# A change to a kernel

A Trainium2 kernel in raw Bass. Each change is traced through the code before it is run; then its result is given, and at the end why.

## The inputs

The reference program's inputs, by name, type and shape:

~~~text
x: float32 [8, 128, 128]
cond_8: float32 [8, 8]
L0_cond_W_base: float32 [128, 128]
L0_cond_b_base: float32 [128]
L0_cond_As: float32 [8, 16, 128]
L0_cond_Bs: float32 [8, 128, 16]
L0_ffn_router_w: float32 [8, 128]
L0_ffn_w1: float32 [8, 512, 128]
L0_ffn_b1: float32 [8, 512]
L0_ffn_w2: float32 [8, 128, 512]
L0_ffn_b2: float32 [8, 128]
L1_cond_W_up: float32 [8, 256, 128]
L1_cond_b_up: float32 [8, 256]
L1_cond_W_gate: float32 [8, 256, 128]
L1_cond_b_gate: float32 [8, 256]
L1_cond_W_down: float32 [8, 128, 256]
L1_cond_b_down: float32 [8, 128]
L1_ffn_Wg: float32 [128, 8]
L1_ffn_W1: float32 [8, 128, 512]
L1_ffn_b1: float32 [8, 512]
L1_ffn_W2: float32 [8, 512, 128]
L1_ffn_b2: float32 [8, 128]
~~~

## The kernel

This version passes the check below. Parts that the changes do not touch are left out, as marked.

~~~python
from contextlib import ExitStack
import numpy as np
import concourse.bass as bass
from concourse import mybir
P = 128
T, C = 1024, 128
NC = T // P
E = 8
R = 16
F = 512
NF = F // P
# ... lines 12 to 35 stand in the diff
    _n += _w
CONSTS = _n
WU, WG, WD, BU, BG, BD = 0, H, 2 * H, 3 * H, 3 * H + 2, 3 * H + 4
CW = 3 * H + 5
def constants():
    t = np.zeros((P, CONSTS), np.float32)
    p = np.arange(P)
    def put(name, v):
        a, b = _AT[name]
        t[:, a:b] = v
    put("ident", np.eye(P))
    put("tri", p[:, None] < p[None, :])
    put("iota", p[None, :])
    put("rev", E - np.arange(E)[None, :])
    put("pcol", p[:, None])
    put("blk0", P * np.arange(E)[None, :])
    e = np.arange(E)
    put("lt", (e[None, :] < e[:, None]).reshape(1, -1))
# ... lines 54 to 64 stand in the diff
        def sem(name):
            return ctx.enter_context(nc.semaphore(name))
        rows0 = nc.dram_tensor("rows0", (T, C), F32).ap()
        rows1 = nc.dram_tensor("rows1", (T, ROW), F32).ap()
        picked = nc.dram_tensor("picked", (K * T, C), F32).ap()
        bank = [ctx.enter_context(nc.psum_tensor(f"bank{i}", [P, 512], F32)) for i in range(8)]
        xT_sb = sb("xT_sb", [P, T])
        x_sb = sb("x_sb", [P, NC, C])
# ... lines 73 to 79 left out
        w1_sb = sb("w1_sb", [P, E * F])
        b1_sb = sb("b1_sb", [P, E * F])
        w2_sb = sb("w2_sb", [P, E * NF * C])
        b2_sb = sb("b2_sb", [P, E * C])
        cw_sb = sb("cw_sb", [P, NC, CW])
        gw_sb = sb("gw_sb", [P, E])
        v1_sb = sb("v1_sb", [P, E, F])
        c1_sb = sb("c1_sb", [P, E * NF])
# ... lines 88 to 95 stand in the diff
        tri = sb("tri", [P, P], BF16)
        iota = sb("iota", [P, P], BF16)
        ones = sb("ones", [P, P], BF16)
        cr2 = sb("cr2", [P, NC])
        hs = sb("hs", [P, T])
        cT = sb("cT", [P, T])
        c_tok = sb("c_tok", [P, NC, C])
# ... lines 103 to 105 left out
        top = sb("top", [P, K, NC])
        mr = sb("mr", [P, NC])
        sel = sb("sel", [P, K, NC, E])
# ... lines 109 to 111 left out
        before = sb("before", [P, E, E])
        cblk = sb("cblk", [P, E])
        cinc = sb("cinc", [P, E])
        base = sb("base", [P, E])
        pos = sb("pos", [P, NC, E])
        psel = sb("psel", [P, K, NC, E])
        posk = sb("posk", [P, K * NC], I32)
        blk = sb("blk", [P, K * NC], I32)
        loc = sb("loc", [P, K * NC], I32)
        slot1h = sb("slot1h", [P, K * NC, P], BF16)
        blk1h = sb("blk1h", [P, K * NC, NBP], BF16)
        blkv = sb("blkv", [P, K * NC, 2, NBP], BF16)
        idxf = sb("idxf", [P, NBP])
        sidx = sb("sidx", [P, NBP], I32)
        gidx = sb("gidx", [P, NBP], I32)
# ... lines 127 to 132 stand in the diff
        dif2 = sb("dif2", [P, NC])
# ... lines 134 to 162 stand in the diff
        pg_ = sb("pg_", [P, NC, E])
        pos1 = sb("pos1", [P, NC, E])
        posi = sb("posi", [P, NC * E], I32)
        half = sb("half", [P, NC * E], I32)
        loc1 = sb("loc1", [P, NC * E], I32)
        one1 = slot1h[:].rearrange("p (r c) s -> p r c s", r=2)
        hlf1h = sb("hlf1h", [P, NC * E, NH], BF16)
        hlfv = sb("hlfv", [P, NC, E, 2, NH], BF16)
        idx1 = sb("idx1", [P, E * NH], I32)
        xg = sb("xg", [P, E * NH, ROW])
        xgT = sb("xgT", [P, 2, CAP])
        h1T = b1_sb[:, K * NC * C:].rearrange("p (r f s) -> p r f s", r=2, f=NF)
        yb = sb("yb", [P, 2, NH, C])
# ... lines 176 to 182 stand in the diff
        lora_h, lora_s, proj, cT_ready, logits = (sem(n) for n in (
            "lora_h", "lora_s", "proj", "cT_ready", "logits"))
        c_turned, c_tok_ready, rows0_written = sem("c_turned"), sem("c_tok_ready"), sem("rows0_written")
# ... lines 186 to 195 stand in the diff
            "d_turned", "row_ready", "logits1", "tanh_ready", "sc_ready", "rows1_written", "out_init"))
        cmp_ready, counted, gteq_ready, prefix1, onehot1, slots1, idx1_ready = (sem(n) for n in (
            "cmp_ready", "counted", "gteq_ready", "prefix1", "onehot1", "slots1", "idx1_ready"))
        gathered1 = [sem(f"gathered1_{e}") for e in range(E)]
# ... lines 200 to 206 stand in the diff
            def load(dst, src, s):
                sp.dma_start(dst, src).then_inc(s, 16)
            load(xT_sb[:], xT, in_cond)
            load(a_sb[:], lora_a, in_cond)
            load(wb_sb[:], w_base, in_cond)
            load(b_sb[:], lora_b, in_cond)
            load(bb_sb[:], b_base, in_cond)
            load(cr_sb[:], cond_rep, in_cond)
# ... lines 215 to 243 stand in the diff
            sp.wait_ge(sc_ready, 1)
# ... lines 245 to 285 stand in the diff
            ident = const("ident")
            pe.wait_ge(in_cond, 16 * N_COND)
            for g in range(2):
                pe.matmul(bank[g][:], a_sb[:], xT_sb[:, 512 * g:512 * g + 512], start=True, stop=True).then_inc(lora_h, 1)
# ... lines 290 to 294 left out
            pe.wait_ge(in_const, 16 * N_CONST)
            for c in range(NC):
                if c % 4 == 0:
                    pe.wait_ge(cT_ready, c // 4 + 1)
                mm = pe.matmul(bank[4][:, E * c:E * c + E], cT[:, P * c:P * c + P], rt_sb[:], start=True, stop=True)
            mm.then_inc(logits, 1)
            for c in range(NC):
                mm = pe.transpose(bank[5 + c // 4][:, P * (c % 4):P * (c % 4) + P], cT[:, P * c:P * c + P], ident)
                if c % 4 == 3:
                    mm.then_inc(c_turned, 1)
# ... lines 305 to 310 left out
            def totals(out_ap, m, width):
                for c in range(NC):
                    mm = pe.matmul(out_ap, ones[:], m[:, c * width:(c + 1) * width], start=(c == 0), stop=(c == NC - 1))
                return mm
# ... lines 315 to 318 left out
            for i in range(K * NC):
                if i % NC == 0:
                    pe.wait_ge(onehots, i // NC + 1)
                mm = pe.matmul(bank[1][:, 0:2 * NBP], slot1h[:, i], blkv[:, i].rearrange("p v b -> p (v b)"),
# ... lines 323 to 372 stand in the diff
                if b >= 2:
                    pe.wait_ge(x1T_ready, b - 1)
                pe.transpose(bank[b % 2][:, 0:P], x1[:, b], ident).then_inc(x1_turned, 1)
            def up_gate(b):
# ... lines 377 to 379 left out
                for m in range(4):
                    mm = pe.matmul(bank[2 + b % 2][:, P * m:P * m + P], cw_sb[:, b, P * m:P * m + P], x1T[:, b % 2],
                                   start=True, stop=True)
                mm.then_inc(upgate, 1)
            def down1(b):
# ... lines 385 to 387 left out
                for h in range(2):
                    mm = pe.matmul(bank[4 + b % 2][:, 0:P], cw_sb[:, b, WD + P * h:WD + P * h + P],
                                   hid[:, b % 2, h], start=(h == 0), stop=(h == 1))
                mm.then_inc(down, 1)
            def turn_d(b):
                pe.wait_ge(dT_ready, b + 1)
                if b >= 1:
                    pe.wait_ge(row_ready, b)
# ... lines 396 to 402 stand in the diff
                if 0 <= b - 1 < NC:
                    up_gate(b - 1)
                if 0 <= b - 2 < NC:
                    down1(b - 2)
# ... lines 407 to 413 stand in the diff
                mm.then_inc(counted, 1)
            pe.wait_ge(gteq_ready, 1)
            running_counts(bank[2][:, 0:NC * E], gteq[:, 0], E)
            running_counts(bank[3][:, 0:NC * E], gteq[:, 1], E)
# ... lines 418 to 427 stand in the diff
                pe.wait_ge(gathered1[e], 16 * NH)
                if e >= 1:
                    pe.wait_ge(xgT_ready, e)
                for h in range(NH):
                    mm = pe.transpose(bank[0][:, P * h:P * h + P], xg[:, e * NH + h, 0:C], ident)
                mm.then_inc(xg_turned, 1)
            def up1(e):
                pe.wait_ge(xgT_ready, e + 1)
                for f in range(NF):
# ... lines 437 to 439 left out
                    mm = pe.matmul(bank[2 + g][:, CAP * (f % 2):CAP * (f % 2) + CAP], v1_sb[:, e, P * f:P * f + P],
                                   xgT[:, e % 2], start=True, stop=True)
                    if f % 2 == 1:
                        mm.then_inc(h1_ready, 1)
            def down_e(e):
                pe.wait_ge(h1T_ready, 4 * (e + 1))
                if e >= 2:
                    pe.wait_ge(y1_ready, e - 1)
                for h in range(NH):
                    for f in range(NF):
# ... lines 450 to 464 stand in the diff
                    down_e(e - 1)
        @block.scalar
        def _(act):
            for g in range(2):
                act.wait_ge(proj, g + 1)
                act.activation(cT[:, 512 * g:512 * g + 512], bank[2 + g][:], ACT.Identity, bias=bb_sb[:]).then_inc(cT_ready, 1)
            for g in range(2):
                act.wait_ge(c_turned, g + 1)
                act.activation(c_tok[:, 4 * g:4 * g + 4].rearrange("p c d -> p (c d)"), bank[5 + g][:], ACT.Copy).then_inc(c_tok_ready, 1)
# ... lines 474 to 502 stand in the diff
                    act.wait_ge(upgate, b - 1)
                act.activation(x1T[:, b % 2], bank[b % 2][:, 0:P], ACT.Copy).then_inc(x1T_ready, 1)
            def silu(b):
# ... lines 506 to 508 left out
                for h in range(2):
                    ins = act.activation(su[:, b % 2, h], bank[2 + b % 2][:, P * h:P * h + P], ACT.Silu,
                                         bias=cw_sb[:, b, BU + h:BU + h + 1])
                ins.then_inc(silu_ready, 1)
            def take_d(b):
                act.wait_ge(down, b + 1)
                act.activation(dT[:, P * b:P * b + P], bank[4 + b % 2][:, 0:P], ACT.Identity,
                               bias=cw_sb[:, b, BD:BD + 1]).then_inc(dT_ready, 1)
            def take_row(b):
                act.wait_ge(d_turned, b + 1)
                act.activation(row[:, b, 0:C], bank[6][:, 0:P], ACT.Copy).then_inc(row_ready, 1)
# ... lines 520 to 530 left out
            def take_xg(e):
# ... lines 532 to 534 left out
                act.activation(xgT[:, e % 2], bank[0][:, 0:CAP], ACT.Copy).then_inc(xgT_ready, 1)
            def gelu(e):
                if e >= 2:
                    act.wait_ge(y1_sent, e - 1)
                for f in range(NF):
                    if f % 2 == 0:
                        act.wait_ge(h1_ready, 2 * e + f // 2 + 1)
                    act.activation(h1T[:, e % 2, f], bank[2 + 2 * (e % 2) + f // 2][:, CAP * (f % 2):CAP * (f % 2) + CAP],
                                   ACT.Gelu, bias=c1_sb[:, e * NF + f:e * NF + f + 1]).then_inc(h1T_ready, 1)
# ... lines 544 to 549 left out
        def _(v):
            done = [0]
            def link(ins):
                done[0] = done[0] + 1
                ins.then_inc(dve, 1)
                v.wait_ge(dve, done[0])
            def bc(ap, dim, n):
                return ap.unsqueeze(dim).to_broadcast([*ap.shape[:dim], n, *ap.shape[dim:]])
            def int_sum(out_ap, in_ap):
                with nc.allow_low_precision(reason="integers, exact in float32"):
                    return v.tensor_reduce(out_ap, in_ap, AX.X, ALU.add)
            link(v.memset(ones[:], 1.0))
            v.wait_ge(in_cond, 16 * N_COND)
            link(v.tensor_scalar(cr2[:], cr_sb[:], LORA_SCALE, None, ALU.mult))
            for g in range(2):
                v.wait_ge(lora_h, g + 1)
                v.tensor_tensor(hs[:, 512 * g:512 * g + 512].rearrange("p (c t) -> p c t", t=P),
                                bank[g][:].rearrange("p (c t) -> p c t", t=P),
                                bc(cr2[:, 4 * g:4 * g + 4], 2, P), ALU.mult).then_inc(lora_s, 1)
            v.wait_ge(in_const, 16 * N_CONST)
# ... lines 570 to 575 left out
            v.tensor_scalar(cexp[:], cmax[:], -1.0, float(E), ALU.mult, ALU.add).then_inc(cexp_ready, 1)
            v.wait_ge(logits, 1)
            link(v.tensor_copy(lg[:].rearrange("p c e -> p (c e)"), bank[4][:, 0:NC * E]))
            for k in range(K):
# ... lines 580 to 585 left out
                if k == 0:
                    link(v.scalar_tensor_tensor(lg2[:], sel[:, 0], NEG, lg[:], ALU.mult, ALU.add))
            v.tensor_tensor(mask[:], sel[:, 0], sel[:, 1], ALU.add).then_inc(mask_ready, 1)
            v.tensor_tensor(dif2[:], top[:, 1], top[:, 0], ALU.subtract)
            v.tensor_tensor(shifted[:], lg[:], bc(top[:, 0], 2, E), ALU.subtract).then_inc(shift_ready, 1)
            v.wait_ge(prefix, 1)
            link(v.tensor_tensor(nbig[:], bc(bank[0][:, 0:E], 2, E), bc(const("blk0"), 1, E), ALU.is_gt))
            link(v.tensor_reduce(nblk[:], nbig[:], AX.X, ALU.add))
            link(v.tensor_tensor(before[:], bc(nblk[:], 1, E), const("lt").rearrange("p (a b) -> p a b", b=E), ALU.mult))
            link(v.tensor_reduce(cblk[:], before[:], AX.X, ALU.add))
            v.tensor_scalar(base[:], cblk[:], float(P), None, ALU.mult)
            link(v.tensor_tensor(cinc[:], cblk[:], nblk[:], ALU.add))
            link(v.tensor_tensor(pos[:], bank[7][:, 0:NC * E].rearrange("p (c e) -> p c e", e=E), bc(base[:], 1, NC), ALU.add))
            for k in range(K):
                ins = v.tensor_tensor(psel[:, k], sel[:, k], pos[:], ALU.mult)
            link(ins)
            link(int_sum(posk[:], psel[:].rearrange("p k c e -> p (k c) e")))
            v.tensor_scalar(blk[:], posk[:], 7, None, ALU.logical_shift_right)
            link(v.tensor_scalar(loc[:], posk[:], P - 1, None, ALU.bitwise_and))
            link(v.tensor_tensor(blk1h[:], bc(iota[:, 0:NBP], 1, K * NC), bc(blk[:], 2, NBP), ALU.is_equal))
            v.tensor_scalar(blkv[:, :, 0], blk1h[:], const("pcol"), None, ALU.mult)
            v.tensor_tensor(blkv[:, :, 1], blk1h[:], bc(const("dval"), 2, NBP), ALU.mult)
            for i in range(K * NC):
                ins = v.tensor_scalar(slot1h[:, i], iota[:], loc[:, i:i + 1], None, ALU.is_equal)
                if i % NC == NC - 1:
# ... lines 611 to 658 stand in the diff
                v.wait_ge(silu_ready, b + 1)
                if b >= 2:
                    v.wait_ge(down, b - 1)
                for h in range(2):
                    ins = v.scalar_tensor_tensor(hid[:, b % 2, h], bank[2 + b % 2][:, P * (2 + h):P * (3 + h)],
                                                 cw_sb[:, b, BG + h:BG + h + 1], su[:, b % 2, h], ALU.add, ALU.mult)
                ins.then_inc(hid_ready, 1)
# ... lines 666 to 690 stand in the diff
            link(v.tensor_tensor(pg_[:], bank[2][:, 0:NC * E].rearrange("p (c e) -> p c e", e=E), gt, ALU.mult))
            link(v.tensor_tensor(pe_[:], bank[3][:, 0:NC * E].rearrange("p (c e) -> p c e", e=E), bc(ngt[:], 1, NC), ALU.add))
            link(v.tensor_tensor(pe_[:], pe_[:], at, ALU.mult))
            link(v.tensor_tensor(pos1[:], pg_[:], pe_[:], ALU.add))
            link(v.tensor_tensor(pg_[:], gt, at, ALU.add))
            link(v.tensor_scalar(pg_[:], pg_[:], -float(T), float(T), ALU.mult, ALU.add))
            link(v.tensor_tensor(posi[:].rearrange("p (c e) -> p c e", e=E), pos1[:], pg_[:], ALU.add))
            v.tensor_scalar(half[:], posi[:], 7, None, ALU.logical_shift_right)
            link(v.tensor_scalar(loc1[:], posi[:], P - 1, None, ALU.bitwise_and))
            link(v.tensor_tensor(hlf1h[:], bc(iota[:, 0:NH], 1, NC * E), bc(half[:], 2, NH), ALU.is_equal))
            v.tensor_scalar(hlfv[:, :, :, 0].rearrange("p c e h -> p (c e) h"), hlf1h[:], const("pcol"), None, ALU.mult)
            v.tensor_tensor(hlfv[:, :, :, 1].rearrange("p c e h -> p c e h"), hlf1h[:].rearrange("p (c e) h -> p c e h", e=E),
                            bc(bc(const("cval"), 2, E), 3, NH), ALU.mult)
            def place(e):
                if e >= 2:
                    v.wait_ge(slots1, e - 1)
                for c in range(NC):
                    ins = v.tensor_scalar(one1[:, e % 2, c], iota[:], loc1[:, c * E + e:c * E + e + 1], None, ALU.is_equal)
                ins.then_inc(onehot1, 1)
# ... lines 710 to 740 stand in the diff
        a(L1_cond_W_up).transpose(0, 2, 1), a(L1_cond_W_gate).transpose(0, 2, 1),
        a(L1_cond_W_down).transpose(0, 2, 1).reshape(E, 2, P, C).transpose(0, 2, 1, 3).reshape(E, P, 2 * C),
        a(L1_cond_b_up).reshape(E, 2, P).transpose(0, 2, 1), a(L1_cond_b_gate).reshape(E, 2, P).transpose(0, 2, 1),
        a(L1_cond_b_down).reshape(E, P, 1)], axis=2)
    laid_out = {
        "xT": xf.T,
        "x": xf,
        "lora_a": a(L0_cond_As).reshape(E * R, C).T,
        "lora_b": a(L0_cond_Bs).transpose(0, 2, 1).reshape(E * R, C),
        "w_base": a(L0_cond_W_base).T,
        "b_base": a(L0_cond_b_base).reshape(C, 1),
        "cond_rep": np.repeat(a(cond_8).T, R, axis=0),
        "cond_row": a(cond_8).reshape(1, NC * E),
        "router": a(L0_ffn_router_w).T,
        "w1": a(L0_ffn_w1).transpose(2, 0, 1).reshape(C, E * F),
        "b1": a(L0_ffn_b1).reshape(1, E * F),
        "w2": a(L0_ffn_w2).transpose(2, 0, 1).reshape(NF, P, E, C).transpose(1, 2, 0, 3).reshape(P, E * NF * C),
        "b2": a(L0_ffn_b2).reshape(1, E * C),
        "cond_w": cond_w,
        "gate_w": a(L1_ffn_Wg),
        "v1": a(L1_ffn_W1).transpose(1, 0, 2).reshape(C, E * F),
        "c1": a(L1_ffn_b1).reshape(E, NF, P).transpose(2, 0, 1).reshape(P, E * NF),
# ... lines 763 to 770 stand in the diff
    for name, v in laid_out.items():
        v = np.ascontiguousarray(v)
        arrays[f"in_{name}"] = v
        args.append(nc.dram_tensor(f"in_{name}", v.shape, mybir.dt.from_np(v.dtype), kind="ExternalInput").ap())
    args.append(nc.dram_tensor("out_x", (T, C), F32, kind="ExternalOutput").ap())
    adaln_moe(nc, *args)
    r = _run(nc, [arrays], core_ids=[0])
    return r.results[0]["out_x"].reshape(NC, P, C)
~~~

## The check

Each version is built for the chip and then run in the instruction-level simulator with its race detector on. The run must end, and the outputs must be finite and agree with the reference within bounds. A version can fail by a data race, a semaphore race, a deadlock, NaN or inf, wrong values, a read of memory that it has not written, or a refusal by the build. The simulator fills memory that was never written with NaN and refuses most reads of bytes that still belong to an earlier tile.

## Change 1, to the kernel above

~~~diff
--- before.py
+++ after.py
@@ -12,24 +12,27 @@
 H = 256
 K = 2
 LORA_SCALE = 32.0 / R
+RING = 4
 NB = K * T // P + E - 1
-NBP = NB + 1
+MIN_GROUPS = K * T // P // RING
+MAX_GROUPS = -(-NB // RING)
+NBP = MAX_GROUPS * RING
 CAP = 256
 NH = CAP // P
 PAD = 4096
 ROW = C + E
-DIGIT = 3
-STEPS = 30 // DIGIT
-NJ = 2 ** DIGIT - 1
+NJ = 8
+STEPS = 9
 NEG = -3.0e38
 F32 = mybir.dt.float32
 BF16 = mybir.dt.bfloat16
 I32 = mybir.dt.int32
+U32 = mybir.dt.uint32
 ALU = mybir.AluOpType
 ACT = mybir.ActivationFunctionType
 AX = mybir.AxisListType
 _WIDTHS = [("ident", P), ("tri", P), ("iota", P), ("rev", E), ("pcol", 1), ("blk0", E), ("lt", E * E),
-           ("dval", K * NC), ("cval", NC)]
+           ("dval", K * NC), ("cval", NC), ("digits", STEPS * NJ)]
 _AT, _n = {}, 0
 for _name, _w in _WIDTHS:
     _AT[_name] = (_n, _n + _w)
@@ -54,11 +57,10 @@
     k, c = np.meshgrid(np.arange(K), np.arange(NC), indexing="ij")
     put("dval", (P * c + T * k - PAD).reshape(1, -1))
     put("cval", P * np.arange(NC)[None, :])
-    shifts = DIGIT * np.arange(STEPS - 1, -1, -1)
-    digits = (np.arange(1, NJ + 1)[None, :] << shifts[:, None]).astype(np.int32)
-    return t, digits.reshape(1, -1), (2.0 ** shifts).astype(np.float32).reshape(1, -1)
+    put("digits", (np.arange(NJ)[None, :] * 0.5 / NJ ** np.arange(STEPS)[:, None]).reshape(1, -1))
+    return t
 def adaln_moe(nc, xT, x, lora_a, lora_b, w_base, b_base, cond_rep, cond_row, router, w1, b1, w2, b2,
-              cond_w, gate_w, v1, c1, v2, c2b, consts, digits, powers, out):
+              cond_w, gate_w, v1, c1, v2, c2b, consts, out):
     with ExitStack() as ctx:
         def sb(name, shape, dt=F32):
             return ctx.enter_context(nc.sbuf_tensor(name, shape, dt))
@@ -88,8 +90,9 @@
         v2_sb = sb("v2_sb", [P, E, NF, C])
         c2b_sb = sb("c2b_sb", [P, E, C])
         cst = sb("cst", [P, CONSTS])
-        dig_sb = sb("dig_sb", [P, STEPS * NJ], I32)
-        pow_sb = sb("pow_sb", [P, STEPS])
+        b1_row = v1_sb[0:1].rearrange("p e f -> p (e f)")
+        b2_row = v2_sb[0:1, 0:2].rearrange("p e f c -> p (e f c)")
+        c2b_row = v2_sb[0:1, 2:4].rearrange("p e f c -> p (e f c)")
         def const(name):
             a, b = _AT[name]
             return cst[:, a:b]
@@ -127,6 +130,8 @@
         bexp = sb("bexp", [1, NBP, E])
         bexf = sb("bexf", [1, NBP])
         bexi = sb("bexi", [1, NBP], I32)
+        nall = sb("nall", [1, 1], I32)
+        more = sb("more", [1, 1], I32)
         shifted = sb("shifted", [P, NC, E])
         expd = sb("expd", [P, NC, E])
         zsum = sb("zsum", [P, NC])
@@ -134,29 +139,28 @@
         wt = sb("wt", [P, K, NC])
         den = sb("den", [P, NC])
         den2 = sb("den2", [P, NC])
-        xs = sb("xs", [P, 2, C])
+        xs = sb("xs", [P, RING, C])
         xsT = sb("xsT", [P, 2, P])
         hb = sb("hb", [P, 2, F])
         hT = sb("hT", [P, 2, F])
         y0 = sb("y0", [P, NBP, C])
         got = b1_sb[:, 0:K * NC * C].rearrange("p (k c d) -> p k c d", k=K, c=NC)
         xa = hs[:].rearrange("p (c d) -> p c d", c=NC)
-        x1 = sb("x1", [P, NC, C])
+        x1 = c_tok
         carg = sb("carg", [1, NC, E])
         cmax = sb("cmax", [1, NC])
         cexp = sb("cexp", [1, NC], I32)
         x1T = sb("x1T", [P, 2, P])
         su = sb("su", [P, 2, 2, P])
         hid = sb("hid", [P, 2, 2, P])
-        dT = sb("dT", [P, T])
+        dT = cT
         row = sb("row", [P, NC, ROW])
         th = sb("th", [P, NC, E])
         sc = sb("sc", [P, NC, E])
-        tau = sb("tau", [P, E], I32)
-        thr = sb("thr", [P, E, NJ], I32)
-        cmp_ = sb("cmp", [P, NC, E * NJ], BF16)
-        flag = sb("flag", [P, E, NJ])
-        inc = sb("inc", [P, E], I32)
+        tau = sb("tau", [P, E])
+        thr = sb("thr", [P, NJ, E])
+        cmp_ = sb("cmp", [P, NC, NJ * E], BF16)
+        reach = sb("reach", [P, NJ, E])
         gteq = sb("gteq", [P, 2, NC * E], BF16)
         ngt = sb("ngt", [P, E])
         pe_ = sb("pe_", [P, NC, E])
@@ -176,7 +180,7 @@
         y1 = sb("y1", [P, 2, NH, C])
         in_cond, in_const, in_w1, in_w2, in_x, in_cw = (sem(n) for n in (
             "in_cond", "in_const", "in_w1", "in_w2", "in_x", "in_cw"))
-        in_gw, in_v = sem("in_gw"), sem("in_v")
+        in_gw, in_v, in_rows, spread = sem("in_gw"), sem("in_v"), sem("in_rows"), sem("spread")
         dve = sem("dve_steps")
         consts_ready = sem("consts_ready")
         cexp_ready = sem("cexp_ready")
@@ -186,10 +190,11 @@
         mask_ready, prefix, onehots, slots = (sem(n) for n in ("mask_ready", "prefix", "onehots", "slots"))
         idx_ready, bexp_ready, shift_ready, exp_ready = (sem(n) for n in (
             "idx_ready", "bexp_ready", "shift_ready", "exp_ready"))
-        gathered = [sem("gathered_even"), sem("gathered_odd")]
-        x_turned, xsT_ready, h_ready, hb_ready, h_turned, hT_ready, y_ready, y_kept, scattered, got_in = (
+        gathered = [sem(f"gathered_{q}") for q in range(RING)]
+        x_turned, xsT_ready, h_ready, hb_ready, h_turned, hT_ready, y_ready, y_kept, scattered, xa_ready = (
             sem(n) for n in ("x_turned", "xsT_ready", "h_ready", "hb_ready", "h_turned", "hT_ready",
-                             "y_ready", "y_kept", "scattered", "got_in"))
+                             "y_ready", "y_kept", "scattered", "xa_ready"))
+        got_in = [sem(f"got_in_{h}") for h in range(2)]
         x1_ready, x1_turned, x1T_ready, upgate, silu_ready, hid_ready, down, dT_ready = (sem(n) for n in (
             "x1_ready", "x1_turned", "x1T_ready", "upgate", "silu_ready", "hid_ready", "down", "dT_ready"))
         d_turned, row_ready, logits1, tanh_ready, sc_ready, rows1_written, out_init = (sem(n) for n in (
@@ -200,7 +205,20 @@
         added = [sem(f"added_{e}") for e in range(E)]
         xg_turned, xgT_ready, h1_ready, h1T_ready, y1_ready, y1_kept, y1_sent = (sem(n) for n in (
             "xg_turned", "xgT_ready", "h1_ready", "h1T_ready", "y1_ready", "y1_kept", "y1_sent"))
-        N_COND, N_CONST, N_V = 6, 3, 4
+        N_COND, N_CONST = 6, 3
+        AHEAD = 3
+        def run_blocks(eng, groups, stages):
+            def step(k, q, first, last=0):
+                for i, stage in enumerate(stages):
+                    if stage and first >= i >= last:
+                        stage(k - i, (q - i) % RING, first - i)
+            for k in range(RING):
+                step(k, k, k)
+            with eng.Fori(1, groups) as g:
+                for q in range(RING):
+                    step(RING * g + q, q, NBP)
+            for j in range(len(stages) - 1):
+                step(groups * RING + j, j, NBP, last=j + 1)
         block = ctx.enter_context(nc.Block())
         @block.sync
         def _(sp):
@@ -215,29 +233,36 @@
             load(cst[:], consts, in_const)
             load(rt_sb[:], router, in_const)
             load(crow[:].rearrange("o b e -> o (b e)"), cond_row, in_const)
+            load(b1_row, b1, in_rows)
+            load(b2_row, b2, in_rows)
+            load(c2b_row, c2b, in_rows)
             load(w1_sb[:], w1, in_w1)
-            load(b1_sb[:], b1.to_broadcast((P, E * F)), in_w1)
             load(w2_sb[:], w2, in_w2)
-            load(b2_sb[:], b2.to_broadcast((P, E * C)), in_w2)
-            load(x_sb[:], x.rearrange("(c p) d -> p c d", p=P), in_x)
-            load(dig_sb[:], digits.to_broadcast((P, STEPS * NJ)), in_x)
-            load(pow_sb[:], powers.to_broadcast((P, STEPS)), in_x)
+            def load_cond(b):
+                e = sp.value_load(cexp[0:1, b:b + 1], min_val=0, max_val=E - 1)
+                load(cw_sb[:, b], cond_w[bass.ds(e, 1)].rearrange("o p w -> (o p) w"), in_cw)
+            sp.wait_ge(cexp_ready, 1)
+            load_cond(0)
             for g in range(2):
                 sp.wait_ge(c_tok_ready, g + 1)
                 load(rows0.rearrange("(c p) d -> p c d", p=P)[:, 4 * g:4 * g + 4], c_tok[:, 4 * g:4 * g + 4],
                      rows0_written)
-            sp.wait_ge(cexp_ready, 1)
-            for b in range(NC):
-                e = sp.value_load(cexp[0:1, b:b + 1], min_val=0, max_val=E - 1)
-                load(cw_sb[:, b], cond_w[bass.ds(e, 1)].rearrange("o p w -> (o p) w"), in_cw)
+            for b in range(1, NC):
+                load_cond(b)
             load(gw_sb[:], gate_w, in_gw)
-            load(v1_sb[:].rearrange("p e f -> p (e f)"), v1, in_v)
-            load(c1_sb[:], c1, in_v)
-            load(v2_sb[:].rearrange("p e f c -> p (e f c)"), v2, in_v)
-            load(c2b_sb[:].rearrange("p e c -> p (e c)"), c2b.to_broadcast((P, E * C)), in_v)
-            sp.wait_ge(scattered, 16 * NB)
-            for k in range(K):
-                load(got[:, k], picked.rearrange("(k c p) d -> k p c d", p=P, k=K)[k], got_in)
+            load(c1_sb[:], c1, in_gw)
+            load(x_sb[:], x.rearrange("(c p) d -> p c d", p=P), in_x)
+            sp.wait_ge(spread, 3)
+            for e in range(0, E):
+                sp.wait_ge(x_turned, e + 2)
+                load(v1_sb[:, e], v1[:, e * F:(e + 1) * F], in_v)
+                load(v2_sb[:, e].rearrange("p f c -> p (f c)"), v2[:, e * NF * C:(e + 1) * NF * C], in_v)
+            groups = sp.value_load(more[0:1, 0:1], min_val=0, max_val=MAX_GROUPS - MIN_GROUPS) + MIN_GROUPS
+            sp.wait_ge(scattered, groups * (16 * RING))
+            for h in range(2):
+                for k in range(K):
+                    load(got[:, k, 4 * h:4 * h + 4],
+                         picked.rearrange("(k c p) d -> k p c d", p=P, k=K)[k, :, 4 * h:4 * h + 4], got_in[h])
             sp.wait_ge(x1_ready, NC)
             load(out.rearrange("(c p) d -> p c d", p=P), x1[:], out_init)
             sp.wait_ge(row_ready, NC)
@@ -245,41 +270,67 @@
             load(rows1.rearrange("(c p) d -> p c d", p=P), row[:], rows1_written)
         @block.gpsimd
         def _(pool):
+            pool.wait_ge(in_rows, 48)
+            pool.partition_broadcast(b1_sb[:], b1_row).then_inc(spread, 1)
+            pool.partition_broadcast(b2_sb[:], b2_row).then_inc(spread, 1)
+            pool.partition_broadcast(c2b_sb[:].rearrange("p e c -> p (e c)"), c2b_row).then_inc(spread, 1)
             pool.wait_ge(idx_ready, 1)
             pool.wait_ge(rows0_written, 32)
+            groups = pool.value_load(more[0:1, 0:1], min_val=0, max_val=MAX_GROUPS - MIN_GROUPS) + MIN_GROUPS
+            def rows_at(idx, i):
+                return bass.IndirectOffsetOnAxis(ap=idx[:, i:i + 1].bitcast(U32), axis=0)
+            def gather(b):
+                if b >= RING:
+                    pool.wait_ge(x_turned, b - RING + 1)
+                pool.indirect_dma_start(out=xs[:, b % RING], out_offset=None, in_=rows0,
+                                        in_offset=rows_at(gidx, b)).then_inc(gathered[b % RING], 16)
             def scatter(b):
                 pool.wait_ge(y_kept, b + 1)
-                pool.indirect_dma_start(out=picked, out_offset=bass.IndirectOffsetOnAxis(ap=sidx[:, b:b + 1].bitcast(mybir.dt.uint32), axis=0),
-                                        in_=y0[:, b], in_offset=None, bounds_check=K * T - 1,
-                                        oob_is_err=False).then_inc(scattered, 16)
+                pool.indirect_dma_start(out=picked, out_offset=rows_at(sidx, b), in_=y0[:, b], in_offset=None,
+                                        bounds_check=K * T - 1, oob_is_err=False).then_inc(scattered, 16)
             LAG = 6
-            for b in range(NB + LAG):
-                if b < NB:
-                    if b >= 2:
-                        pool.wait_ge(x_turned, b - 1)
-                    pool.indirect_dma_start(out=xs[:, b % 2], out_offset=None, in_=rows0,
-                                            in_offset=bass.IndirectOffsetOnAxis(ap=gidx[:, b:b + 1].bitcast(mybir.dt.uint32), axis=0)
-                                            ).then_inc(gathered[b % 2], 16)
-                if b >= LAG:
-                    scatter(b - LAG)
-            pool.wait_ge(rows1_written, 16)
-            for e in range(E):
+            def move_group(g):
+                for b in range(RING * g, RING * g + RING):
+                    gather(b)
+                    if b >= LAG:
+                        scatter(b - LAG)
+            def move_rest(g):
+                def last():
+                    for b in range(RING * g - LAG, RING * g):
+                        scatter(b)
+                if g == MAX_GROUPS:
+                    last()
+                    return
+                with pool.If(groups > g):
+                    move_group(g)
+                    move_rest(g + 1)
+                with pool.Else():
+                    last()
+            for g in range(MIN_GROUPS):
+                move_group(g)
+            move_rest(MIN_GROUPS)
+            def gather1(e):
                 pool.wait_ge(idx1_ready, e + 1)
                 for h in range(NH):
                     i = e * NH + h
                     pool.indirect_dma_start(out=xg[:, i], out_offset=None, in_=rows1,
-                                            in_offset=bass.IndirectOffsetOnAxis(ap=idx1[:, i:i + 1].bitcast(mybir.dt.uint32), axis=0)
-                                            ).then_inc(gathered1[e], 16)
-            pool.wait_ge(out_init, 16)
-            for e in range(E):
+                                            in_offset=rows_at(idx1, i)).then_inc(gathered1[e], 16)
+            def add(e):
                 pool.wait_ge(y1_kept, e + 1)
                 if e:
                     pool.wait_ge(added[e - 1], 16 * NH)
                 for h in range(NH):
                     i = e * NH + h
-                    pool.indirect_dma_start(out=out, out_offset=bass.IndirectOffsetOnAxis(ap=idx1[:, i:i + 1].bitcast(mybir.dt.uint32), axis=0),
-                                            in_=y1[:, e % 2, h], in_offset=None,
-                                            compute_op=ALU.add).then_inc(added[e], 16)
+                    pool.indirect_dma_start(out=out, out_offset=rows_at(idx1, i), in_=y1[:, e % 2, h],
+                                            in_offset=None, compute_op=ALU.add).then_inc(added[e], 16)
+            pool.wait_ge(rows1_written, 16)
+            for e in range(AHEAD + 2):
+                gather1(e)
+            pool.wait_ge(out_init, 16)
+            for e in range(E):
+                add(e)
+                if e + AHEAD + 2 < E:
+                    gather1(e + AHEAD + 2)
             pool.wait_ge(added[E - 1], 16 * NH)
         @block.tensor
         def _(pe):
@@ -323,50 +374,38 @@
                                start=(i == 0), stop=(i == K * NC - 1))
             mm.then_inc(slots, 1)
             pe.wait_ge(bexp_ready, 1)
-            pe.wait_ge(in_w1, 32)
-            pe.wait_ge(in_w2, 32)
-            def turn_x(k, q):
-                pe.wait_ge(gathered[q], 16 * (k // 2 + 1) if isinstance(k, int) else (k - q) * 8 + 16)
-                pe.transpose(bank[q][:, 0:P], xs[:, q], ident).then_inc(x_turned, 1)
-            def up(k, q, guard=True):
+            groups = pe.value_load(more[0:1, 0:1], min_val=0, max_val=MAX_GROUPS - MIN_GROUPS) + MIN_GROUPS
+            pe.wait_ge(in_w1, 16)
+            pe.wait_ge(in_w2, 16)
+            def turn_x(k, q, n):
+                pe.wait_ge(gathered[q], (k - q) * (16 // RING) + 16)
+                if n >= 2:
+                    pe.wait_ge(xsT_ready, k - 1)
+                pe.transpose(bank[q % 2][:, 0:P], xs[:, q], ident).then_inc(x_turned, 1)
+            def up(k, q, n):
                 e = pe.value_load(bexi[0:1, bass.ds(k, 1)], min_val=0, max_val=E - 1)
                 pe.wait_ge(xsT_ready, k + 1)
-                if guard:
+                if n >= 2:
                     pe.wait_ge(hb_ready, k - 1)
-                pe.matmul(bank[2 + q][:], xsT[:, q], w1_sb[:, bass.ds(e * F, F)], start=True, stop=True).then_inc(h_ready, 1)
-            def turn_h(k, q, guard=True):
+                pe.matmul(bank[2 + q % 2][:], xsT[:, q % 2], w1_sb[:, bass.ds(e * F, F)], start=True,
+                          stop=True).then_inc(h_ready, 1)
+            def turn_h(k, q, n):
                 pe.wait_ge(hb_ready, k + 1)
-                if guard:
+                if n >= 2:
                     pe.wait_ge(hT_ready, k - 1)
                 for f in range(NF):
-                    mm = pe.transpose(bank[4 + q][:, P * f:P * f + P], hb[:, q, P * f:P * f + P], ident)
+                    mm = pe.transpose(bank[4 + q % 2][:, P * f:P * f + P], hb[:, q % 2, P * f:P * f + P], ident)
                 mm.then_inc(h_turned, 1)
-            def down0(k, q, guard=True):
+            def down0(k, q, n):
                 e = pe.value_load(bexi[0:1, bass.ds(k, 1)], min_val=0, max_val=E - 1)
                 pe.wait_ge(hT_ready, k + 1)
-                if guard:
+                if n >= 2:
                     pe.wait_ge(y_kept, k - 1)
                 for f in range(NF):
-                    mm = pe.matmul(bank[6 + q][:, 0:C], hT[:, q, P * f:P * f + P],
+                    mm = pe.matmul(bank[6 + q % 2][:, 0:C], hT[:, q % 2, P * f:P * f + P],
                                    w2_sb[:, bass.ds(e * (NF * C) + f * C, C)], start=(f == 0), stop=(f == NF - 1))
                 mm.then_inc(y_ready, 1)
-            def step(k, q, n=None):
-                n = k if n is None else n
-                if n + 1 < NB:
-                    turn_x(k + 1, 1 - q)
-                if 0 <= n < NB:
-                    up(k, q, n >= 2)
-                if 0 <= n - 1 < NB:
-                    turn_h(k - 1, 1 - q, n - 1 >= 2)
-                if 0 <= n - 2 < NB:
-                    down0(k - 2, q, n - 2 >= 2)
-            for k in range(-1, 4):
-                step(k, k % 2)
-            with pe.Fori(2, (NB - 1) // 2) as i:
-                step(2 * i, 0, 4)
-                step(2 * i + 1, 1, 4)
-            for k in range(NB - 1, NB + 2):
-                step(k, k % 2)
+            run_blocks(pe, groups, [turn_x, up, turn_h, down0])
             pe.wait_ge(in_cw, 16 * NC)
             def turn_x1(b):
                 pe.wait_ge(x1_ready, b + 1)
@@ -396,7 +435,7 @@
                 pe.transpose(bank[6][:, 0:P], dT[:, P * b:P * b + P], ident).then_inc(d_turned, 1)
                 mm = pe.matmul(bank[7][:, E * b:E * b + E], dT[:, P * b:P * b + P], gw_sb[:], start=True, stop=True)
                 return mm
-            pe.wait_ge(in_gw, 16)
+            pe.wait_ge(in_gw, 32)
             for b in range(NC + 3):
                 if b < NC:
                     turn_x1(b)
@@ -407,7 +446,7 @@
                 if 0 <= b - 3 < NC:
                     mm = turn_d(b - 3)
             mm.then_inc(logits1, 1)
-            with pe.Fori(0, STEPS) as s:
+            for s in range(STEPS):
                 pe.wait_ge(cmp_ready, s + 1)
                 for c in range(NC):
                     mm = pe.matmul(bank[0][:, 0:E * NJ], ones[:], cmp_[:, c], start=(c == 0), stop=(c == NC - 1))
@@ -418,10 +457,10 @@
             totals(bank[4][:, 0:E], gteq[:, 0], E).then_inc(prefix1, 1)
             def find_slots(e):
                 pe.wait_ge(onehot1, e + 1)
-                if e >= 2:
-                    pe.wait_ge(idx1_ready, e - 1)
+                if e:
+                    pe.wait_ge(idx1_ready, e)
                 for c in range(NC):
-                    mm = pe.matmul(bank[(1, 5)[e % 2]][:, 0:2 * NH], one1[:, e % 2, c],
+                    mm = pe.matmul(bank[1][:, 0:2 * NH], one1[:, e % 2, c],
                                    hlfv[:, c, e].rearrange("p v h -> p (v h)"), start=(c == 0), stop=(c == NC - 1))
                 mm.then_inc(slots1, 1)
             def turn_xg(e):
@@ -450,15 +489,15 @@
                         mm = pe.matmul(bank[6 + e % 2][:, C * h:C * h + C], h1T[:, e % 2, f, P * h:P * h + P],
                                        v2_sb[:, e, f], start=(f == 0), stop=(f == NF - 1))
                 mm.then_inc(y1_sent, 1)
-            pe.wait_ge(in_v, 16 * N_V)
-            for e in range(E):
+            pe.wait_ge(in_v, 16 * 2 * E)
+            for e in range(AHEAD):
                 find_slots(e)
             turn_xg(0)
             for e in range(E + 1):
-                if e == 1:
-                    pe.wait_ge(idx1_ready, E)
                 if e < E:
                     up1(e)
+                if e + AHEAD < E:
+                    find_slots(e + AHEAD)
                 if e + 1 < E:
                     turn_xg(e + 1)
                 if e >= 1:
@@ -474,29 +513,19 @@
             act.wait_ge(shift_ready, 1)
             act.activation(expd[:], shifted[:], ACT.Exp).then_inc(exp_ready, 1)
             act.activation(den[:], dif2[:], ACT.Exp).then_inc(exp_ready, 1)
-            def take_x(k, q, guard=True):
+            def take_x(k, q, n):
                 act.wait_ge(x_turned, k + 1)
-                if guard:
+                if n >= 2:
                     act.wait_ge(h_ready, k - 1)
-                act.activation(xsT[:, q], bank[q][:, 0:P], ACT.Copy).then_inc(xsT_ready, 1)
-            def take_h(k, q, guard=True):
+                act.activation(xsT[:, q % 2], bank[q % 2][:, 0:P], ACT.Copy).then_inc(xsT_ready, 1)
+            def take_h(k, q, n):
                 act.wait_ge(h_turned, k + 1)
-                if guard:
+                if n >= 2:
                     act.wait_ge(y_ready, k - 1)
-                act.activation(hT[:, q], bank[4 + q][:], ACT.Relu).then_inc(hT_ready, 1)
-            def step(k, q, n=None):
-                n = k if n is None else n
-                if n + 1 < NB:
-                    take_x(k + 1, 1 - q, n + 1 >= 2)
-                if 0 <= n - 1 < NB:
-                    take_h(k - 1, 1 - q, n - 1 >= 2)
-            for k in range(-1, 4):
-                step(k, k % 2)
-            with act.Fori(2, (NB - 1) // 2) as i:
-                step(2 * i, 0, 4)
-                step(2 * i + 1, 1, 4)
-            for k in range(NB - 1, NB + 1):
-                step(k, k % 2)
+                act.activation(hT[:, q % 2], bank[4 + q % 2][:], ACT.Relu).then_inc(hT_ready, 1)
+            act.wait_ge(bexp_ready, 1)
+            groups = act.value_load(more[0:1, 0:1], min_val=0, max_val=MAX_GROUPS - MIN_GROUPS) + MIN_GROUPS
+            run_blocks(act, groups, [take_x, None, take_h])
             def take_x1(b):
                 act.wait_ge(x1_turned, b + 1)
                 if b >= 2:
@@ -611,48 +640,43 @@
                     ins.then_inc(onehots, 1)
             link(v.tensor_tensor(bexp[:], bc(cinc[0:1], 1, NBP), bc(iota[0:1, 0:NBP], 2, E), ALU.is_le))
             link(v.tensor_reduce(bexf[:], bexp[:], AX.X, ALU.add))
+            link(v.tensor_scalar(nall[:], cinc[0:1, E - 1:E], float(RING - 1 - RING * MIN_GROUPS), None, ALU.add))
+            link(v.tensor_scalar(more[:], nall[:], 2, None, ALU.logical_shift_right))
             v.tensor_scalar(bexi[:], bexf[:], float(E - 1), None, ALU.min).then_inc(bexp_ready, 1)
             v.wait_ge(slots, 1)
             link(v.tensor_reduce(idxf[:], bank[1][:, 0:2 * NBP].rearrange("p (v b) -> p b v", v=2), AX.X, ALU.add))
             link(v.tensor_scalar(sidx[:], idxf[:], float(PAD), None, ALU.add))
             v.tensor_scalar(gidx[:], sidx[:], T - 1, None, ALU.bitwise_and).then_inc(idx_ready, 1)
-            v.wait_ge(in_w1, 32)
-            v.wait_ge(in_w2, 32)
-            def add_b1(k, q, guard=True):
+            v.wait_ge(spread, 3)
+            def add_b1(k, q, n):
                 e = v.value_load(bexi[0:1, bass.ds(k, 1)], min_val=0, max_val=E - 1)
                 v.wait_ge(h_ready, k + 1)
-                if guard:
+                if n >= 2:
                     v.wait_ge(h_turned, k - 1)
-                v.tensor_tensor(hb[:, q], bank[2 + q][:], b1_sb[:, bass.ds(e * F, F)], ALU.add).then_inc(hb_ready, 1)
-            def add_b2(k, q):
+                v.tensor_tensor(hb[:, q % 2], bank[2 + q % 2][:], b1_sb[:, bass.ds(e * F, F)], ALU.add).then_inc(hb_ready, 1)
+            def add_b2(k, q, n):
                 e = v.value_load(bexi[0:1, bass.ds(k, 1)], min_val=0, max_val=E - 1)
                 v.wait_ge(y_ready, k + 1)
-                v.tensor_tensor(y0[:, bass.ds(k, 1)].rearrange("p o c -> p (o c)"), bank[6 + q][:, 0:C],
+                v.tensor_tensor(y0[:, bass.ds(k, 1)].rearrange("p o c -> p (o c)"), bank[6 + q % 2][:, 0:C],
                                 b2_sb[:, bass.ds(e * C, C)], ALU.add).then_inc(y_kept, 1)
-            def step(k, q, n=None):
-                n = k if n is None else n
-                if 0 <= n < NB:
-                    add_b1(k, q, n >= 2)
-                if 0 <= n - 2 < NB:
-                    add_b2(k - 2, q)
             v.wait_ge(bexp_ready, 1)
-            for k in range(0, 4):
-                step(k, k % 2)
-            with v.Fori(2, (NB - 1) // 2) as i:
-                step(2 * i, 0, 4)
-                step(2 * i + 1, 1, 4)
-            for k in range(NB - 1, NB + 2):
-                step(k, k % 2)
+            groups = v.value_load(more[0:1, 0:1], min_val=0, max_val=MAX_GROUPS - MIN_GROUPS) + MIN_GROUPS
+            run_blocks(v, groups, [None, add_b1, None, add_b2])
             v.wait_ge(exp_ready, 2)
             link(v.tensor_reduce(zsum[:], expd[:], AX.X, ALU.add))
             link(v.scalar_tensor_tensor(den2[:], zsum[:], 1e-9, den[:], ALU.mult, ALU.add))
             link(v.tensor_scalar(den2[:], den2[:], 1.0, None, ALU.add))
             link(v.reciprocal(wt[:, 0], den2[:]))
             link(v.tensor_tensor(wt[:, 1], wt[:, 0], den[:], ALU.mult))
-            v.wait_ge(in_x, 48)
-            v.wait_ge(got_in, 32)
+            v.wait_ge(in_x, 16)
+            def add_first(c):
+                v.wait_ge(got_in[c // 4], 32)
+                v.scalar_tensor_tensor(xa[:, c], got[:, 0, c], wt[:, 0, c:c + 1], x_sb[:, c], ALU.mult, ALU.add).then_inc(xa_ready, 1)
+            add_first(0)
             for c in range(NC):
-                link(v.scalar_tensor_tensor(xa[:, c], got[:, 0, c], wt[:, 0, c:c + 1], x_sb[:, c], ALU.mult, ALU.add))
+                if c + 1 < NC:
+                    add_first(c + 1)
+                v.wait_ge(xa_ready, c + 1)
                 v.scalar_tensor_tensor(x1[:, c], got[:, 1, c], wt[:, 1, c:c + 1], xa[:, c], ALU.mult, ALU.add).then_inc(x1_ready, 1)
             v.wait_ge(in_cw, 16 * NC)
             for b in range(NC):
@@ -666,25 +690,20 @@
             v.wait_ge(tanh_ready, 1)
             link(v.tensor_scalar(sc[:], th[:], 1.0, 0.5, ALU.add, ALU.mult))
             v.tensor_copy(row[:, :, C:ROW], sc[:]).then_inc(sc_ready, 1)
-            link(v.memset(tau[:], 0))
-            first = done[0]
-            PER = 4
-            with v.Fori(0, STEPS) as s:
-                done[0] = first + s * PER
-                link(v.tensor_tensor(thr[:], bc(tau[:], 2, NJ), bc(dig_sb[:, bass.ds(s * NJ, NJ)], 1, E), ALU.bitwise_or))
-                v.tensor_tensor(cmp_[:].rearrange("p c (e j) -> p c e j", j=NJ), bc(sc[:], 3, NJ),
-                                bc(thr[:].bitcast(F32), 1, NC), ALU.is_ge).then_inc(cmp_ready, 1)
+            link(v.memset(tau[:], 0.0))
+            for s in range(STEPS):
+                digit = const("digits")[:, NJ * s:NJ * s + NJ]
+                link(v.tensor_tensor(thr[:], bc(tau[:], 1, NJ), bc(digit, 2, E), ALU.add))
+                v.tensor_tensor(cmp_[:].rearrange("p c (j e) -> p c j e", j=NJ), bc(sc[:], 2, NJ),
+                                bc(thr[:], 1, NC), ALU.is_ge).then_inc(cmp_ready, 1)
                 v.wait_ge(counted, s + 1)
-                link(v.tensor_scalar(flag[:].rearrange("p e j -> p (e j)"), bank[0][:, 0:E * NJ], float(CAP),
-                                     pow_sb[:, bass.ds(s, 1)], ALU.is_ge, ALU.mult))
-                link(int_sum(inc[:], flag[:]))
-                link(v.tensor_tensor(tau[:], tau[:], inc[:], ALU.bitwise_or))
-            done[0] = first + STEPS * PER
-            tauf = tau[:].bitcast(F32)
+                link(v.scalar_tensor_tensor(reach[:], bank[0][:, 0:E * NJ].rearrange("p (j e) -> p j e", j=NJ), float(CAP),
+                                            thr[:], ALU.is_ge, ALU.mult))
+                link(v.tensor_reduce(tau[:], reach[:].rearrange("p j e -> p e j"), AX.X, ALU.max))
             gt = gteq[:, 0].rearrange("p (c e) -> p c e", e=E)
             at = gteq[:, 1].rearrange("p (c e) -> p c e", e=E)
-            v.tensor_tensor(gt, sc[:], bc(tauf, 1, NC), ALU.is_gt)
-            ins = v.tensor_tensor(at, sc[:], bc(tauf, 1, NC), ALU.is_equal)
+            v.tensor_tensor(gt, sc[:], bc(tau[:], 1, NC), ALU.is_gt)
+            ins = v.tensor_tensor(at, sc[:], bc(tau[:], 1, NC), ALU.is_equal)
             ins.then_inc(gteq_ready, 1)
             v.wait_ge(prefix1, 1)
             v.tensor_copy(ngt[:], bank[4][:, 0:E])
@@ -710,31 +729,32 @@
             def index(e):
                 v.wait_ge(slots1, e + 1)
                 int_sum(idx1[:, NH * e:NH * e + NH],
-                        bank[(1, 5)[e % 2]][:, 0:2 * NH].rearrange("p (v h) -> p h v", v=2)).then_inc(idx1_ready, 1)
-            for e in range(E + 1):
-                if e < E:
-                    place(e)
-                if e:
-                    index(e - 1)
-            v.wait_ge(in_v, 16 * N_V)
-            for e in range(E):
+                        bank[1][:, 0:2 * NH].rearrange("p (v h) -> p h v", v=2)).then_inc(idx1_ready, 1)
+            def score(e):
                 v.wait_ge(y1_sent, e + 1)
                 if e >= 2:
                     v.wait_ge(added[e - 2], 16 * NH)
-                ins = v.tensor_tensor(yb[:, e % 2], bank[6 + e % 2][:, 0:NH * C].rearrange("p (h c) -> p h c", c=C),
-                                      bc(c2b_sb[:, e], 1, NH), ALU.add)
-                ins.then_inc(y1_ready, 1)
+                v.tensor_tensor(yb[:, e % 2], bank[6 + e % 2][:, 0:NH * C].rearrange("p (h c) -> p h c", c=C),
+                                bc(c2b_sb[:, e], 1, NH), ALU.add).then_inc(y1_ready, 1)
                 v.wait_ge(y1_ready, e + 1)
                 for h in range(NH):
                     ins = v.tensor_scalar(y1[:, e % 2, h], yb[:, e % 2, h], xg[:, e * NH + h, C + e:C + e + 1], None, ALU.mult)
                 ins.then_inc(y1_kept, 1)
+            place(0)
+            for e in range(E + AHEAD + 1):
+                if e + 1 < E:
+                    place(e + 1)
+                if e < E:
+                    index(e)
+                if 0 <= e - AHEAD - 1 < E:
+                    score(e - AHEAD - 1)
 def kernel(x, cond_8, L0_cond_W_base, L0_cond_b_base, L0_cond_As, L0_cond_Bs, L0_ffn_router_w, L0_ffn_w1,
            L0_ffn_b1, L0_ffn_w2, L0_ffn_b2, L1_cond_W_up, L1_cond_b_up, L1_cond_W_gate, L1_cond_b_gate,
            L1_cond_W_down, L1_cond_b_down, L1_ffn_Wg, L1_ffn_W1, L1_ffn_b1, L1_ffn_W2, L1_ffn_b2):
     import concourse.bacc as _bacc
     from concourse.bass_utils import run_bass_kernel_spmd as _run
     a = np.asarray
-    table, digits, powers = constants()
+    table = constants()
     xf = a(x).reshape(T, C)
     parts = (P, E, F // P, C)
     cond_w = np.concatenate([
@@ -763,8 +783,6 @@
         "v2": a(L1_ffn_W2).reshape(E, NF, P, C).transpose(2, 0, 1, 3).reshape(P, E * NF * C),
         "c2b": a(L1_ffn_b2).reshape(1, E * C),
         "consts": table,
-        "digits": digits,
-        "powers": powers,
     }
     nc = _bacc.Bacc("TRN2", target_bir_lowering=False, num_devices=1)
     arrays, args = {}, []
~~~

### Trace

1. The hunks, in order.
 - Constants: RING=4, NB=23, MIN_GROUPS=4, MAX_GROUPS=6, NBP=24 (as before). NJ=8, STEPS=9, and a `digits` column group of 72.
 - `adaln_moe` loses `digits` and `powers`.
 - `b1_row`, `b2_row`, `c2b_row` alias partition 0 of `v1_sb` and `v2_sb`.
 - New `nall`, `more`; `xs` has 4 slots; `x1 = c_tok`, `dT = cT`; `tau`, `thr`, `reach` are float.
 - Semaphores: `in_rows`, `spread`, four `gathered`, two `got_in`, `xa_ready`.
 - `run_blocks` replaces the three step loops on PE, ACT and DVE.
 - SP: row loads, reordered loads, per-expert `v1`/`v2`, a run-time `scattered` wait, split `got`.
 - Pool: `partition_broadcast`, ring gathers, nested If/Else, gathers interleaved with adds.
 - PE: guards, the unrolled `counted` loop, `find_slots` on bank 1 only, running ahead.
 - DVE: group count, `add_first`, float radix search, place/index/score pipeline.
 - `laid_out` drops two entries.

2. Load counts. `in_const` still gets cst, rt and crow: N_CONST=3. `in_rows` gets three loads, wait 48. `in_w1` and `in_w2` get one each, waits 16. `in_gw` gets gate_w and c1, wait 32. `in_x` gets one, wait 16. `in_v` gets 2 per expert, wait 16\*2\*8=256. All agree. The argument order after the removals ends `c2b, consts, out`, matching `laid_out`.

3. Row aliases. `b1_row` is 4096 floats of `v1_sb`; `b2_row` is 2\*4\*128=1024 of `v2_sb`; `c2b_row` is the next 1024. Could an expert's weights overwrite a row before it is spread? `sp.wait_ge(spread, 3)` precedes the first `v1_sb` and `v2_sb` loads, and each broadcast carries its own increment. DVE reads `b1_sb`, `b2_sb` and later `c2b_sb` after its own `v.wait_ge(spread, 3)`. The three Pool instructions have disjoint outputs and none reads another's output, so the Trainium skill's GPSIMD warning about consecutive Pool instructions has no hold. Its SBUF operands are legal for Pool. The Trainium skill does not say more about this instruction's limits.

4. `c1_sb` moved to `in_gw`. ACT reads it in `gelu` after `h1_ready`, from PE work after `pe.wait_ge(in_gw, 32)`. Closed.

5. Group count. `nall` = total - 13, `more` = that shifted right by 2. Total 16 gives 3>>2=0, so 4 groups; 17 gives 1, so 5 groups; 23 gives 10>>2=2, so 6. The total is at least 16, so no negative shift. Both writes are linked before `bexp_ready`. PE, ACT and DVE wait on that; Pool waits on the later `idx_ready`; SP waits on `x_turned` 9, which PE makes after `bexp_ready`. All `value_load`s are ordered.

6. `run_blocks` on PE. Prologue k=0: turn_x(0). k=3: turn_x(3), up(2), turn_h(1), down0(0). Loop g=1..groups-1 (the old `Fori(2, 11)` followed by k=22 shows an exclusive end). With 4 groups the last trip is k=12..15. The epilogue has j=0 with stages 1..3 at k=16 (up(15), turn_h(14), down0(13)), j=1 with turn_h(15), down0(14), and j=2 with down0(15). ACT's list of three gives take_h(14) and take_h(15); DVE gives add_b1(15), add_b2(13), (14), (15). Every stage runs 16 times. At 6 groups the top index is 23, inside NBP.

7. Guards take n=first-i. In the prologue up(2) has n=2 and waits `hb_ready` 1. In the loop n is at least 21. For k=4, turn_x waits `gathered[0]` at 4\*4+16=32, the second gather of that slot. Parities agree: (q-i)%4%2 is the parity of k-i. Bank k%2 is rewritten only after `xsT_ready` k-1, when take_x(k-2) has read it. Hb, hT and y banks have the same two-back waits.

8. Ring and scatter. gather(4) waits `x_turned` 1, so slot 0 has been read. The two in-flight gathers of one slot never overlap. With LAG 6, group 1 scatters blocks 0 and 1; after group 3 blocks up to 9 are out, and `last()` at g=4 covers 10..15. If group 4 also runs, it scatters 10..13 and the inner `last()` 14..19. SP waits groups\*64, the exact total. Unused slots yield `sidx`=4096, above 2047 and dropped, and `gidx`=0, a valid row. How the builder pairs `pool.Else()` with an outer If after a nested pair is not printed; this stays an unknown.

9. Is `x1 = c_tok` safe? The DMA that reads `c_tok` counts on `rows0_written`; Pool waits 32 on it before gathers, and DVE writes `x1` after `got_in`, which follows `scattered`. `dT = cT`: PE's early reads of `cT` precede its `down` increments, on which `take_d` waits. Closed.

10. `got` overlays `b1_sb`. It is written after every scatter, hence after every `y_kept`, which follows each add_b1 on DVE. Each `got_in[h]` gets two DMAs, wait 32. `add_first(c+1)` goes out ahead of `xa_ready` c+1; the increments come from one FIFO engine, so c+1 means xa[c] is done.

11. Radix search. Digits are j\*0.5/8^s, the last unit 2^-25. Could the 256th score fall between candidates? `sc` is (th+1)\*0.5: for th below 0, th+1 is a multiple of 2^-24, so `sc` is a multiple of 2^-25; for th at or above 0, of 2^-24. Below 0.5 every sum is exact. Above, odd last digits round to neighbouring 2^-24 multiples, but the comparison and the stored maximum use that same rounded `thr`. j=0 keeps `tau` always reachable (count 1024 at 0). So tau equals the 256th score exactly.

12. Layout there: `cmp_` is (j e), so PSUM columns 0..63 are (j e), as `reach` reads them. It has one PSUM input and one SBUF input, within the PSUM rule in the Trainium skill. `cmp_` is rewritten only after `counted` s+1, bank 0 only after the next `cmp_ready`, and `thr`, `reach`, `tau` go through `link`.

13. L1 pipeline. Bank 1 is rewritten after `idx1_ready` e, so index(e-1) has read it. Experts' up banks are 2..5, bank 0 turns, banks 6 and 7 go down: no clash. `place(e)` reuses a half after `slots1` e-1.

14. Cycle test. PE: slots 0,1,2, turn_xg(0), up1(0), slots 3, turn_xg(1), up1(1), slots 4, turn_xg(2), down_e(0). DVE reaches index(4) before score(0); slots 4 comes before down_e(0). Pool's first five gathers need `idx1_ready` 5, but gathers 0 and 1 are issued earlier, so PE reaches slots 4. Then add(0) and gather1(5) (slots 5 on PE trip 2) precede turn_xg(5) on trip 4. turn_xg(7) on trip 6 needs gather1(7) after add(2), whose down_e(2) is on trip 3. score(2) waits `added[0]`, already issued. DVE ends at trip 11 with score(7). No cycle.

15. SP's order: `cexp_ready` and `c_tok_ready` depend on nothing SP issues later; `x_turned` 9 is below the minimum 16 blocks. SBUF falls, since `x1` and `dT` (8 KiB per partition) go and `xs` adds 1 KiB.

16. No fault was found. The riskiest new access is the aliased row space, closed by `sp.wait_ge(spread, 3)`; next is the L1 interleaving, closed in step 14. What remains is builder behaviour with run-time loop ends, nested Else and `partition_broadcast`. The forecast is a pass.

Verdict before the run: it passes the check (chance of passing: 77 in 100).

### Result

The version passed the check.

## Why change 1 passed

A near version deadlocked:

~~~text
DeadlockException: Deadlock detected!
simulate(): machine quiescent with 41 timeline(s) still parked — deadlock:
  core 0 I-1717: parked on SemWait { wait: SyncWait { sync_type: semaphore, id: 187, ant_name: Some("y1_ready"), wait_mode: sem_ge_imm, wait_value: Some(3), wait_reg: None }, receive_overhead_ns: 29 }
  core 0 I-2021: parked on SemWait { wait: SyncWait { sync_type: semaphore, id: 189, ant_name: Some("y1_sent"), wait_mode: sem_ge_imm, wait_value: Some(5), wait_reg: None }, receive_overhead_ns: 4 }
[cut]
~~~

From that version to this one:

~~~diff
--- before.py
+++ after.py
@@ -310,6 +310,5 @@
                 move_group(g)
             move_rest(MIN_GROUPS)
-            pool.wait_ge(rows1_written, 16)
-            for e in range(E):
+            def gather1(e):
                 pool.wait_ge(idx1_ready, e + 1)
                 for h in range(NH):
@@ -317,6 +316,5 @@
                     pool.indirect_dma_start(out=xg[:, i], out_offset=None, in_=rows1,
                                             in_offset=rows_at(idx1, i)).then_inc(gathered1[e], 16)
-            pool.wait_ge(out_init, 16)
-            for e in range(E):
+            def add(e):
                 pool.wait_ge(y1_kept, e + 1)
                 if e:
@@ -324,7 +322,14 @@
                 for h in range(NH):
                     i = e * NH + h
-                    pool.indirect_dma_start(out=out, out_offset=rows_at(idx1, i),
-                                            in_=y1[:, e % 2, h], in_offset=None,
-                                            compute_op=ALU.add).then_inc(added[e], 16)
+                    pool.indirect_dma_start(out=out, out_offset=rows_at(idx1, i), in_=y1[:, e % 2, h],
+                                            in_offset=None, compute_op=ALU.add).then_inc(added[e], 16)
+            pool.wait_ge(rows1_written, 16)
+            for e in range(AHEAD + 2):
+                gather1(e)
+            pool.wait_ge(out_init, 16)
+            for e in range(E):
+                add(e)
+                if e + AHEAD + 2 < E:
+                    gather1(e + AHEAD + 2)
             pool.wait_ge(added[E - 1], 16 * NH)
         @block.tensor
~~~

The easiest place to break is the loop between Pool and DVE in the last expert stage. `score(e)` waits `added[e - 2]`, so `score(2)` needs `add(0)`. DVE runs `index(e)` and then `score(e - AHEAD - 1)` in trip e: trip 6 is `index(6)`, `score(2)`, and `index(7)` comes only in trip 7.

The near version issued every gather before the first add. Its gather for e=7 waits `idx1_ready` 8, hence `index(7)`, behind `score(2)`, which waits for an add queued behind that gather. That closes a cycle.

The message fits. `y1_ready` 3 is what `score(2)` must supply; the parked wait is likely `down_e(4)` on PE, since the `y1_ready` wait inside `score(2)` stands behind its wait on `added[0]`. `y1_sent` 5 is likely `gelu(6)`, waiting for `down_e(4)`. The Pool wait itself is not in the printed part.

Here `for e in range(AHEAD + 2)` issues gathers 0 to 4 only, then `add(e)` precedes `gather1(e + AHEAD + 2)`. `add(0)` is ahead of the gathers for 5, 6 and 7. `gather1(5)` needs `index(5)`, in trip 5, after `score(0)` but before `score(1)`; `gather1(7)` follows `add(2)`. The rule comes from the code: a queue must not put a wait ahead of the work that satisfies it.

The trace in hindsight. The forecast was right. Step 14 decided it: it set `add(0)` before `gather1(5)` and closed `score(2)` with "waits `added[0]`, already issued". That is the line the near version breaks, though the step did not spell out that `index(7)` stands behind `score(2)`. Step 16 ranked the aliased row space above this interleaving; the near run shows the interleaving failing, while no printed run shows the row space failing.

The doubts left in steps 8 and 16, on nested `pool.Else()`, run-time loop ends and `partition_broadcast`, were builder guesses; the pass settles them for the build and for the paths this input took in the simulator. Behaviour on the chip is not run.

To carry over. When a queue's gathers are run ahead of its accumulating adds, follow the index that the last early gather needs back through the other engine's program order, and check that it does not stand behind a wait on one of those adds.
